# A change to a kernel

A Trainium2 kernel in raw Bass. Each change is traced through the code before it is run; then its result is given, and at the end why.

## The kernel

This version passes the check below. Parts that the changes do not touch are left out, as marked.

~~~python
from contextlib import ExitStack
import concourse.bass as bass
from concourse import mybir
F32 = mybir.dt.float32
F32R = mybir.dt.float32r
F16 = mybir.dt.float16
BF16 = mybir.dt.bfloat16
ALU = mybir.AluOpType
ACT = mybir.ActivationFunctionType
AX = mybir.AxisListType
P = 128
MASKED = -3.0e38
LN_EPS = 1e-5
LN_B_EPS = 1e-3
TINY = 1e-30
UNIT_ROWS = [(0, 1), (2,), (3,)]
NU = len(UNIT_ROWS)
PAIR_AT = {0: 0, 1: 128, 2: 0, 3: 0}
def unit_blocks(u):
    return [(i, j) for i in UNIT_ROWS[u] for j in range(i + 1)]
def hybrid_kernel(nc, x_in, a_wq, a_wk, a_wv, a_wo, b_wq, b_wk, b_wv, b_wo, gamma, beta,
                  f_win, f_bin, f_w1, f_b1, f_w2, f_b2, f_wout, f_bout, out):
    B, S, D = x_in.shape
    H, _, E = b_wq.shape
    O = a_wq.shape[0]
    M, INNER = f_w1.shape
    QB = S // P
    NT = B * QB
    OC = O // P
    HP = H // 2
    PAIRS = B * HP
    J = INNER // 2
    SLOTS = 2 * HP
    assert D == P and S == 4 * P and 2 * E == P and 2 * M == P and H * E == O
    with ExitStack() as ctx:
        def sb(name, shape, dt=F32):
            return ctx.enter_context(nc.sbuf_tensor(name, shape, dt))
        sems = {}
        def sem(name):
            if name not in sems:
                sems[name] = ctx.enter_context(nc.semaphore(name))
            return sems[name]
        def wait(eng, name, count):
            if isinstance(count, int) and count <= 0:
                return
            eng.wait_ge(sem(name), count)
        wide = [ctx.enter_context(nc.psum_tensor(f"wide{i}", [P, 2, 512], F32)) for i in range(2)]
        bank = [wide[0][:, 0, :], wide[0][:, 1, :], wide[1][:, 0, :], wide[1][:, 1, :]]
        bank += [ctx.enter_context(nc.psum_tensor(f"bank{i}", [P, 512], F32))[:, :] for i in range(4, 8)]
        ident = sb("ident", [P, P])
        ident_bf = sb("ident_bf", [P, P], BF16)
        mask_bf = sb("mask_bf", [P, P], BF16)
        rs_power = sb("rs_power", [P, QB])
        minus_one = sb("minus_one", [P, QB])
        ln_eps = sb("ln_eps", [P, QB])
        ln_b_eps = sb("ln_b_eps", [P, QB])
        gamma_sb = sb("gamma_sb", [P, P])
        beta_sb = sb("beta_sb", [P, P])
        bout_sb = sb("bout_sb", [P, P])
        win2 = sb("win2", [P, 2, M])
        wout2 = sb("wout2", [P, P])
        JA = J - 2
        w2_out = sb("w2_out", [P, J - JA, P])
        w1_2 = sb("w1_2", [P, J])
        b1_2 = sb("b1_2", [P, J])
        w2_2 = sb("w2_2", [P, J])
        b2_2 = sb("b2_2", [P, 1])
        bin_2 = sb("bin_2", [P, 1])
        qk_a = sb("qk_a", [P, P])
        vo_a = sb("vo_a", [P, P])
        wq_parts = sb("wq_parts", [P, HP, 2, P], F32R)
        wk_parts = sb("wk_parts", [P, HP, 2, P], F32R)
        wv_b_hi = sb("wv_b_hi", [P, O], F32R)
        wv_b_lo = sb("wv_b_lo", [P, O], F32R)
        wo_up = sb("wo_up", [P, HP, P])
        largest = sb("largest", [P, 1])
        largest_all = sb("largest_all", [P, 1])
        scale_up = sb("scale_up", [P, 1])
        scale_down = sb("scale_down", [P, 1])
        x_sb = sb("x_sb", [P, NT, P])
        y_res = sb("y_res", [P, NT, P])
        xt_hi = sb("xt_hi", [P, B * S], F32R)
        xt_lo = sb("xt_lo", [P, B * S], F32R)
        prob_2 = [sb(f"prob_2{u}", [P, 1024]) for u in range(NU)]
        prob_hl = [sb(f"prob_hl{u}", [P, 2048], F16) for u in range(NU)]
        prob = [prob_2[u][:, 0:512] for u in range(NU)]
        at_p_t = [prob_hl[u][:, 0:1024].bitcast(F32) for u in range(NU)]
        around = ExitStack()
        def around_heads(name, shape, dt=F32):
            return around.enter_context(nc.sbuf_tensor(name, shape, dt))
        at_x = around_heads("at_x", [P, S])
        at_g = around_heads("at_g", [P, S])
        at_v = around_heads("at_v", [P, 2, S])
        ffn_x = around_heads("ffn_x", [P, S])
        around.close()
        prob_t = [sb(f"prob_t{u}", [P, 16, P], F16) for u in range(NU)]
        q_sb = [sb(f"q_sb{k}", [P, S]) for k in range(2)]
        k_sb = [sb(f"k_sb{k}", [P, S]) for k in range(2)]
        ctx_sb = sb("ctx_sb", [P, QB, 2, E])
        ctx_t = sb("ctx_t", [P, S])
        ffn_s = sb("ffn_s", [P, S])
        ffn_g = sb("ffn_g", [P, S])
        def split_product(pe, dst, lhs_hi, lhs_lo, rhs_hi, rhs_lo, start=True, stop=True):
            pe.matmul(dst, lhs_hi, rhs_hi, start=start, stop=False)
            pe.matmul(dst, lhs_hi, rhs_lo, start=False, stop=False)
            return pe.matmul(dst, lhs_lo, rhs_hi, start=False, stop=stop)
        def scores(pe, dst, u):
            for i in UNIT_ROWS[u]:
                c, n = PAIR_AT[i], (i + 1) * P
                pe.matmul(dst[:, c:c + n], at_g[:, i * P:(i + 1) * P], at_x[:, 0:n], start=(i == UNIT_ROWS[u][0]),
                          stop=False)
            for i in UNIT_ROWS[u]:
                c = PAIR_AT[i] + i * P
                last = pe.matmul(dst[:, c:c + P], ident_bf[:, :], mask_bf[:, :], start=False,
                                 stop=(i == UNIT_ROWS[u][-1]))
            return last
        def row_maxima(dve, src, u, neg_max):
            for i in UNIT_ROWS[u]:
                c = PAIR_AT[i]
                last = dve.tensor_reduce(neg_max[:, i:i + 1], src[:, c:c + (i + 1) * P], AX.X, ALU.max,
                                         negate=True)
            return last
        def exponentials(act, src, u, neg_max, sums):
            for i in UNIT_ROWS[u]:
                c, n = PAIR_AT[i], (i + 1) * P
                last = act.activation(prob[u][:, c:c + n], src[:, c:c + n], ACT.Exp,
                                      bias=neg_max[:, i:i + 1], accum_out=sums[:, i:i + 1])
            return last
        def transposes(pe, dst, src, n):
            for k in range(n):
                last = pe.transpose(dst[:, k * P:(k + 1) * P], src[:, k * P:(k + 1) * P], ident[:, :])
            return last
        def weighted_values(pe, u, v):
            for k, (i, j) in enumerate(unit_blocks(u)):
                last = pe.matmul(UO[:, i * P:(i + 1) * P], at_p_t[u][:, k * P:(k + 1) * P], v[:, j * P:(j + 1) * P],
                                 start=(j == 0), stop=(j == i))
            return last
        def prepare_loads_scalar(act):
            for k, (dst, src) in enumerate(a_loads):
                act.dma_start(dst, src).then_inc(sem(LOADED_QK_A if k < 2 else LOADED_A), 16)
        def load_tokens(sp, *bs):
            for b in bs:
                sp.dma_start(x_sb[:, seq(b), :], x_tiles[:, seq(b), :]).then_inc(sem(f"x_in{b}"), 16)
        def prepare_loads_sync(sp):
            load_tokens(sp, 0)
            sp.wait_ge(sem("b2_zeroed"), 1)
            for dst, src in f_loads[:4]:
                sp.dma_start(dst, src).then_inc(sem(LOADED_F), 16)
            load_tokens(sp, 1)
            for dst, src in f_loads[4:]:
                sp.dma_start(dst, src).then_inc(sem(LOADED_F), 16)
            load_tokens(sp, 2)
            sp.wait_ge(sem(LOADED_A), 2 * 16)
            load_tokens(sp, 3)
            for dst, src in b_loads:
                sp.dma_start(dst, src).then_inc(sem(LOADED_B), 16)
            load_tokens(sp, *range(4, B))
        def prepare_gpsimd(pool):
            pool.memset(ident[:, :], 0.0).then_inc(sem("const_0"), 1)
            pool.memset(ident_bf[:, :], 0.0).then_inc(sem("const_0"), 1)
            pool.memset(mask_bf[:, :], 0.0).then_inc(sem("const_0"), 1)
            for m, value in ((rs_power, -0.5), (minus_one, -1.0), (ln_eps, LN_EPS), (ln_b_eps, LN_B_EPS)):
                pool.memset(m[:, :], value).then_inc(sem("const_0"), 1)
            pool.memset(b2_2[:, :], 0.0).then_inc(sem("b2_zeroed"), 1)
            pool.wait_ge(sem("const_0"), 7)
            for m in (ident, ident_bf):
                pool.affine_select(out=m[:, :], in_=m[:, :], compare_op=ALU.not_equal, fill=1.0, base=0,
                                   pattern=[[-1, P]], channel_multiplier=1).then_inc(sem("consts"), 1)
            pool.affine_select(out=mask_bf[:, :], in_=mask_bf[:, :], compare_op=ALU.is_ge, fill=MASKED, base=0,
                               pattern=[[-1, P]], channel_multiplier=1).then_inc(sem("consts"), 1)
            pool.wait_ge(sem("const_0"), 7)
            front_gpsimd(pool, -2)
            front_gpsimd(pool, -1)
        def scale_gpsimd(pool):
            pool.wait_ge(sem("largest"), 1)
            pool.partition_all_reduce(largest_all[:, :], largest[:, :], P, bass.bass_isa.ReduceOp.max)\
                .then_inc(sem("largest_all"), 1)
        def prepare_tensor(pe):
            pe.wait_ge(sem("consts"), 3)
            attn_turn_tensor(pe, 0)
            pe.wait_ge(sem(LOADED_QK_A), 2 * 16)
            for c in range(OC):
                last = pe.matmul(bank[0][:, 0:P], wq_a[:, c, :], wk_a[:, c, :], start=(c == 0), stop=(c == OC - 1))
            last.then_inc(sem("qk_a_ps"), 1)
            pe.wait_ge(sem("qk_a"), 1)
            attn_g_tensor(pe, 0)
            pe.wait_ge(sem(LOADED_A), 2 * 16)
            for c in range(OC):
                last = pe.transpose(bank[1 + c // 4][:, (c % 4) * P:(c % 4 + 1) * P], wo_a[:, c * P:(c + 1) * P],
                                    ident[:, :])
                if c % 4 == 3:
                    last.then_inc(sem("wo_a_t_ps"), 1)
            pe.wait_ge(sem("wo_a_t"), 2)
            for c in range(OC):
                last = pe.matmul(bank[7][:, 0:P], wv_a[:, c, :], wo_a_t[:, c, :], start=(c == 0), stop=(c == OC - 1))
            last.then_inc(sem("vo_a_ps"), 1)
            pe.wait_ge(sem("vo_a"), 1)
            attn_v_tensor(pe, 0)
        def prepare_scalar(act):
            attn_x_scalar(act, 0)
            act.wait_ge(sem("qk_a_ps"), 1)
            act.activation(qk_a[:, :], bank[0][:, 0:P], ACT.Copy, scale=float(O) ** -0.5).then_inc(sem("qk_a"), 1)
            attn_g_scalar(act, 0)
            act.wait_ge(sem("wo_a_t_ps"), 2)
            act.copy(wo_a_t[:, 4:8, :], bank[2][:, :]).then_inc(sem("wo_a_t"), 1)
            act.wait_ge(sem("vo_a_ps"), 1)
            act.copy(vo_a[:, :], bank[7][:, 0:P]).then_inc(sem("vo_a"), 1)
            attn_v_scalar(act, 0)
        def prepare_vector(dve):
            front_norm_vector(dve, 0)
            front_norm_vector(dve, 1)
            dve.wait_ge(sem("wo_a_t_ps"), 1)
            dve.tensor_copy(wo_a_t[:, 0:4, :], bank[1][:, :]).then_inc(sem("wo_a_t"), 1)
        def largest_vector(dve):
            dve.wait_ge(sem(LOADED_B), ALL_B)
            dve.tensor_reduce(largest[:, 0:1], wv_b[:, :, :], AX.XY, ALU.max, apply_absolute_value=True)\
                .then_inc(sem("largest"), 1)
        def split_weights_scalar(act):
            act.wait_ge(sem(LOADED_B), ALL_B)
            for w, parts in ((wq_b, wq_parts), (wk_b, wk_parts)):
                act.copy(parts[:, :, 0, :], w[:, :, :].rearrange("p (c h) e -> p c (h e)", h=2))\
                    .then_inc(sem("wqk_hi"), 1)
            act.wait_ge(sem("wv_b_scaled"), 1)
            act.copy(wv_b_hi[:, :], wv_b[:, :, :]).then_inc(sem("wv_b_hi"), 1)
        def scale_weights_vector(dve):
            dve.wait_ge(sem("largest_all"), 1)
            dve.tensor_scalar_max(scale_up[:, :], largest_all[:, :], TINY).then_inc(sem("scale_up"), 1)
            dve.wait_ge(sem("scale_up"), 1)
            dve.reciprocal(scale_down[:, :], scale_up[:, :]).then_inc(sem("scale_down"), 1)
            dve.wait_ge(sem("scale_down"), 1)
            dve.tensor_scalar(wv_b[:, :, :], wv_b[:, :, :], scale_down[:, 0:1], None, ALU.mult)\
                .then_inc(sem("wv_b_scaled"), 1)
            dve.tensor_scalar(wo_up[:, :, :], wo_b[:, :, :], scale_up[:, 0:1], None, ALU.mult)\
                .then_inc(sem("wo_up"), 1)
        def split_weights_vector(dve):
            for k, (w, parts) in enumerate(((wq_b, wq_parts), (wk_b, wk_parts))):
                dve.wait_ge(sem("wqk_hi"), k + 1)
                dve.tensor_tensor(parts[:, :, 1, :], w[:, :, :].rearrange("p (c h) e -> p c (h e)", h=2),
                                  parts[:, :, 0, :].bitcast(F32), ALU.subtract).then_inc(sem("wqk_lo"), 1)
            dve.wait_ge(sem("wv_b_hi"), 1)
            dve.wait_ge(sem("wv_b_scaled"), 1)
            dve.tensor_tensor(wv_b_lo[:, :], wv_b[:, :, :].rearrange("p h e -> p (h e)"), wv_b_hi[:, :].bitcast(F32),
                              ALU.subtract).then_inc(sem("wv_b_lo"), 1)
        class Norm:
            def __init__(self, name, eps, applied=True):
                self.name, self.eps = name, eps
                self.stats = sb(f"{name}_stats", [P, QB, 6])
                self.mean_var = sb(f"{name}_mean_var", [P, QB, 2])
                self.neg_mean = sb(f"{name}_neg_mean", [P, QB])
                self.var_eps = sb(f"{name}_var_eps", [P, QB])
                self.rstd = sb(f"{name}_rstd", [P, QB])
                if applied:
                    self.y = sb(f"{name}_y", [P, QB, P])
                self.settle = sb(f"{name}_settle", [P, 2])
            def tokens(self):
                return self.y[:, :, :].rearrange("p a d -> p (a d)")
        def norm_statistics(dve, norm, src, n):
            wait(dve, f"{norm.name}_mv", n)
            for i in range(QB):
                last = dve.bn_stats(norm.stats[:, i, :], src(i))
            last.then_inc(sem(f"{norm.name}_st"), 1)
            wait(dve, f"{norm.name}_y", n)
            wait(dve, f"{norm.name}_st", n + 1)
            dve.memset(norm.settle[:, 0:1], 0.0)
            for i in range(QB):
                last = dve.bn_aggr(norm.mean_var[:, i, :], norm.stats[:, i, :])
            last.then_inc(sem(f"{norm.name}_mv"), 1)
        def norm_apply(pool, norm, src, n, free=(), dst=None):
            name = norm.name
            wait(pool, f"{name}_mv", n + 1)
            pool.tensor_tensor(norm.neg_mean[:, :], norm.mean_var[:, :, 0], minus_one[:, :], ALU.mult)\
                .then_inc(sem(f"{name}_small"), 1)
            pool.tensor_tensor(norm.var_eps[:, :], norm.mean_var[:, :, 1], norm.eps[:, :], ALU.add)\
                .then_inc(sem(f"{name}_small"), 1)
            wait(pool, f"{name}_small", 3 * n + 2)
            pool.tensor_tensor(norm.rstd[:, :], norm.var_eps[:, :], rs_power[:, :], ALU.pow)\
                .then_inc(sem(f"{name}_small"), 1)
            for s, c in free:
                wait(pool, s, c)
            wait(pool, f"{name}_small", 3 * n + 3)
            pool.tensor_tensor(norm.settle[:, 1:2], minus_one[:, 0:1], minus_one[:, 0:1], ALU.mult)
            for i in range(QB):
                last = pool.tensor_scalar(dst(i) if dst else norm.y[:, i, :], src(i), norm.neg_mean[:, i:i + 1],
                                          norm.rstd[:, i:i + 1], ALU.add, ALU.mult)
            last.then_inc(sem(f"{name}_y"), 1)
        ffn_norm = Norm("fn", ln_eps)
        ffn_xb = sb("ffn_xb", [P, 2 * QB, P])
        x_attn = sb("x_attn", [P, QB, P])
        x_ffn = sb("x_ffn", [P, QB, P])
        x_done = sb("x_done", [P, QB, P])
        def seq(b):
            return bass.ds(b * QB, QB)
        def ffn_project_pe(pe, bk, n, before=()):
            wait(pe, f"fn_y", n + 1)
            for s, c in before:
                wait(pe, s, c)
            transposes(pe, bk, ffn_norm.tokens(), QB)\
                .then_inc(sem("f_xt_ps"), 1)
        def ffn_s_pe(pe, bk, n):
            wait(pe, "f_xt", n + 1)
            pe.matmul(bk[:, :], win2[:, :, :].rearrange("p a m -> p (a m)"), ffn_x[:, :], start=True, stop=True)\
                .then_inc(sem("f_s_ps"), 1)
        def ffn_out_pe(pe, bk, n):
            wait(pe, "f_relu", J * n + J)
            wait(pe, "f_add", JA * n + JA)
            for i in range(QB):
                t = slice(i * P, (i + 1) * P)
                pe.matmul(bk[:, t], ffn_g[:, t], wout2[:, :], start=True, stop=False)
                for j in range(JA, J):
                    last = pe.matmul(bk[:, t], ffn_relu[:, j % RELUS, t], w2_out[:, j - JA, :], start=False,
                                     stop=(j == J - 1))
            last.then_inc(sem("f_o_ps"), 1)
        def ffn_x_act(act, bk, n):
            wait(act, "f_xt_ps", n + 1)
            wait(act, "f_s_ps", n)
            act.copy(ffn_x[:, :], bk[:, :]).then_inc(sem("f_xt"), 1)
        def ffn_s_act(act, bk, n):
            wait(act, "f_s_ps", n + 1)
            wait(act, "f_relu", J * n)
            act.activation(ffn_s[:, :], bk[:, :], ACT.Identity, bias=bin_2[:, 0:1]).then_inc(sem("f_s"), 1)
        def ffn_relu_act(act, n, j):
            if j == 0:
                wait(act, "f_s", n + 1)
            if j >= RELUS:
                wait(act, "f_add", JA * n + j - RELUS + 1)
            elif (j + RELUS) >= JA:
                wait(act, "f_o_ps", n)
            else:
                wait(act, "f_add", JA * (n - 1) + j + RELUS + 1)
            act.activation(ffn_relu[:, j % RELUS, :], ffn_s[:, :], ACT.Relu, bias=b1_2[:, j:j + 1],
                           scale=w1_2[:, j:j + 1]).then_inc(sem("f_relu"), 1)
        def ffn_add_dve(dve, n, j):
            wait(dve, "f_relu", J * n + j + 1)
            if j == 0:
                wait(dve, "f_o_ps", n)
                dve.tensor_scalar(ffn_g[:, :], ffn_relu[:, 0, :], w2_2[:, 0:1], b2_2[:, 0:1], ALU.mult, ALU.add)\
                    .then_inc(sem("f_add"), 1)
            else:
                wait(dve, "f_add", JA * n + j)
                dve.scalar_tensor_tensor(out=ffn_g[:, :], in0=ffn_relu[:, j % RELUS, :], scalar=w2_2[:, j:j + 1],
                                         in1=ffn_g[:, :], op0=ALU.mult, op1=ALU.add)\
                    .then_inc(sem("f_add"), 1)
        def ffn_xb_pool(pool, n, x_written):
            wait(pool, "f_x2", n - 1)
            wait(pool, *x_written)
            pool.tensor_tensor(ffn_xb[:, n % 2 * QB:(n % 2 + 1) * QB, :], x_ffn[:, :, :], bout_sb[:, :].unsqueeze(1).broadcast_to([P, QB, P]), ALU.add)\
                .then_inc(sem("f_xb"), 1)
        def ffn_x_dve(dve, bk, n):
            wait(dve, "f_o_ps", n + 1)
            wait(dve, "f_xb", n + 1)
            dve.tensor_tensor(x_sb[:, seq(n), :], bk[:, :].rearrange("p (a d) -> p a d", d=P),
                              ffn_xb[:, n % 2 * QB:(n % 2 + 1) * QB, :], ALU.add)\
                .then_inc(sem("f_x2"), 1)
        at_norm = Norm("at", ln_eps)
        b_norm = Norm("bn", ln_eps)
        at_neg_max = sb("at_neg_max", [P, QB])
        at_sum = sb("at_sum", [P, QB])
        at_rsum = sb("at_rsum", [P, QB])
        SC, TR, GX, UO, FB = bank[0:3], bank[3:5], bank[5], bank[6], bank[7]
        def holds(step, first, last):
            return first <= step <= last
        def attn_turn_tensor(pe, b):
            wait(pe, "at_y", b + 1)
            transposes(pe, GX, at_norm.tokens(), QB).then_inc(sem("at_xt_ps"), 1)
        def attn_v_tensor(pe, b):
            wait(pe, "at_x", b + 1)
            wait(pe, "at_p", NU * (b - 1) + 1)
            for i in range(QB):
                last = pe.matmul(SC[0][:, i * P:(i + 1) * P], at_x[:, i * P:(i + 1) * P], vo_a[:, :],
                                 start=True, stop=True)
            last.then_inc(sem("at_v_ps"), 1)
        def attn_g_tensor(pe, b):
            wait(pe, "at_x", b + 1)
            pe.matmul(GX[:, :], qk_a[:, :], at_x[:, :], start=True, stop=True).then_inc(sem("at_g_ps"), 1)
        def attn_x_scalar(act, b):
            wait(act, "at_xt_ps", b + 1)
            wait(act, "at_s", NU * b)
            wait(act, "at_v_ps", b)
            act.copy(at_x[:, :], GX[:, :]).then_inc(sem("at_x"), 1)
        def attn_v_scalar(act, b):
            wait(act, "at_v_ps", b + 1)
            wait(act, "at_pv", NU * (b - 1))
            act.copy(at_v[:, b % 2, :], SC[0][:, :]).then_inc(sem("at_v"), 1)
        def attn_g_scalar(act, b):
            wait(act, "at_g_ps", b + 1)
            wait(act, "at_s", NU * b)
            act.copy(at_g[:, :], GX[:, :]).then_inc(sem("at_g"), 1)
        def front_norm_vector(dve, b):
            wait(dve, f"x_in{b}", 16)
            norm_statistics(dve, at_norm, lambda i: x_sb[:, b * QB + i, :], b)
        def front_parts(b):
            return (holds(b, -2, B - 3), holds(b, -1, B - 2), holds(b, 0, B - 1), holds(b, 1, B),
                    holds(b, 2, B + 1), holds(b, 3, B + 2))
        def front_tensor(pe, b):
# ... lines 395 to 419 left out
            if ffn_1:
                ffn_project_pe(pe, SC[2], b - 1, before=[("at_p", NU * (b + 1)) if attn_2 else ("f_s", b - 1)])
            if attn_2:
                for u in range(NU):
# ... lines 424 to 434 left out
            def relus(*js):
                if ffn_2:
                    for j in js:
                        ffn_relu_act(act, b - 2, j)
            def turned(u):
                if attn_2:
                    wait(act, "at_pt_ps", NU * b + u + 1)
                    wait(act, "at_pv", NU * (b - 1) + u + 1)
                    w = len(unit_blocks(u)) * P
                    act.copy(at_p_t[u][:, 0:w], TR[u % 2][:, 0:w]).then_inc(sem("at_pt"), 1)
# ... lines 445 to 472 left out
            def adds(*js):
                if ffn_2:
                    for j in js:
                        if j < JA:
                            ffn_add_dve(dve, b - 2, j)
# ... lines 478 to 510 left out
        def front_gpsimd(pool, b):
            norm, attn_1, attn_2, ffn_1, ffn_2, turn = front_parts(b)
            if ffn_1:
                ffn_xb_pool(pool, b - 1, ("at_x2", b))
            if turn:
                norm_apply(pool, b_norm, lambda i: x_sb[:, (b - 3) * QB + i, :], b - 3,
                           dst=lambda i: y_res[:, (b - 3) * QB + i, :])
            if norm:
                norm_apply(pool, at_norm, lambda i: x_sb[:, (b + 2) * QB + i, :], b + 2, free=[("at_xt_ps", b + 2)])
            if attn_2:
                norm_apply(pool, ffn_norm, lambda i: x_ffn[:, i, :], b, free=[("f_xt_ps", b)])
        NS = 2 * NU
        staging = ExitStack()
        def staged(name, shape):
            return staging.enter_context(nc.sbuf_tensor(name, shape, F32))
        wq_a = staged("wq_a", [P, OC, P])
        wk_a = staged("wk_a", [P, OC, P])
        wv_a = staged("wv_a", [P, OC, P])
        wo_a = staged("wo_a", [P, O])
        wq_b = staged("wq_b", [P, H, E])
        wk_b = staged("wk_b", [P, H, E])
        wv_b = staged("wv_b", [P, H, E])
        wo_b = staged("wo_b", [P, HP, P])
        wo_a_t = staged("wo_a_t", [P, OC, P])
        staging.close()
        LOADED_QK_A, LOADED_A, LOADED_B, LOADED_F = "load_qk_a", "load_a", "load_b", "load_f"
        a_loads = [(wq_a[:, :, :], a_wq.rearrange("(c p) i -> p c i", p=P)),
                   (wk_a[:, :, :], a_wk.rearrange("(c p) i -> p c i", p=P)),
                   (wo_a[:, :], a_wo),
                   (wv_a[:, :, :], a_wv.rearrange("(c p) i -> p c i", p=P))]
        b_loads = [(wq_b[:, :, :], b_wq.rearrange("h d e -> d h e")),
                   (wk_b[:, :, :], b_wk.rearrange("h d e -> d h e")),
                   (wv_b[:, :, :], b_wv.rearrange("h d e -> d h e")),
                   (wo_b[:, :, :], b_wo.rearrange("(c p) d -> p c d", p=P))]
        f_loads = [(win2[:, 0, :], f_win), (win2[:, 1, :], f_win),
                   (wout2[0:M, :], f_wout), (wout2[M:P, :], f_wout),
                   (w1_2[0:M, :], f_w1[:, 0:J]), (w1_2[M:P, :], f_w1[:, J:INNER]),
                   (b1_2[0:M, :], f_b1[:, 0:J]), (b1_2[M:P, :], f_b1[:, J:INNER]),
                   (w2_2[0:M, :], f_w2[:, 0:J]), (w2_2[M:P, :], f_w2[:, J:INNER]),
                   (bin_2[0:M, :], f_bin.rearrange("(m o) -> m o", o=1)),
                   (bin_2[M:P, :], f_bin.rearrange("(m o) -> m o", o=1)),
                   (b2_2[0:M, :], f_b2.rearrange("(m o) -> m o", o=1)),
                   (gamma_sb[:, :], gamma.rearrange("(o d) -> o d", o=1).broadcast_to([P, P])),
                   (beta_sb[:, :], beta.rearrange("(o d) -> o d", o=1).broadcast_to([P, P])),
                   (bout_sb[:, :], f_bout.rearrange("(o d) -> o d", o=1).broadcast_to([P, P]))]
        x_tiles = x_in.rearrange("b (n p) d -> p (b n) d", p=P)
        out_tiles = out.rearrange("b (n p) d -> p (b n) d", p=P)
        ALL_B, ALL_F = 16 * len(b_loads), 16 * len(f_loads)
        v_hi = sb("v_hi", [P, SLOTS * QB * P], F16)
        v_lo = sb("v_lo", [P, SLOTS * QB * P], F16)
        RELUS = 4
        ffn_relu = v_hi[:, 0:2 * RELUS * S].bitcast(F32).rearrange("p (r t) -> p r t", t=S)
        neg_max = [sb(f"neg_max{k}", [P, 2, QB]) for k in range(2)]
        sums = [sb(f"sums{k}", [P, 2, QB]) for k in range(2)]
        rsum = [sb(f"rsum{k}", [P, 2, QB]) for k in range(2)]
        QK, CT, MB, YA = bank[4], bank[5], bank[6], bank[7]
        VB = [MB, CT, YA, bank[0]]
        VSLICES = 2 * QB
        LAG = 4
        SCALE_STEP, SPLIT_STEP = 2, B
        DRAIN = 2 * HP + 3
        relu_two = sb("relu_two", [P, 2, S])
        ffn_xt = x_attn[:, :, :].rearrange("p a d -> p (a d)")
        x_beta, y_gb = at_norm.y, b_norm.y
        y_norm = Norm("yn", ln_b_eps, applied=False)
        def relu_at(b, p, s):
            if b == B and p > 0:
                k = (p - 1) * NU + s
                return (B - 2, k) if k < J else None
            c, j = (b - 2, p - 1) if p > 0 else (b - 3, J - 1)
            return (c, j) if s == 0 and 0 <= c < B and c != B - 2 else None
        def adds_at(b, p, s):
            found = []
            c, j = (b - 2, p - 2) if p > 1 else (b - 3, J - 2 + p)
            if s == 1 and 0 <= c < B and c != B - 2:
                found.append((c, j))
            k = (p - 1) * NU + s
            if b == B and 0 < k <= J:
                found.append((B - 2, k - 1))
            return found
        def leaves(b, p):
            if b == B and p == 4:
                return B - 2
            return b - 3 if p == 1 and 0 <= b - 3 < B and b - 3 != B - 2 else None
        def pair_exists(b, p):
            return 0 <= HP * b + p < PAIRS
        def earlier(b, p, n):
            return (b, p - n) if p >= n else (b - 1, p - n + HP)
        def later(b, p):
            return (b, p + 1) if p + 1 < HP else (b + 1, 0)
        def number(b, p):
            return b * HP + p
        def unit_width(u):
            return len(unit_blocks(u)) * P
        def score_banks(p, u):
            return wide[(NU * p + u) % 2]
        def v_slot_at(b, p):
            return (b % 2 * HP + p) * (QB * P)
        def v_dst(buf, b, k):
            whole = buf[:, :].rearrange("p (s r) -> p s r", r=QB * P)
            slot = b % 2 * HP + k % 2 * (HP // 2)
            return whole[:, bass.ds(slot, HP // 2), bass.ds(k // 2 * P, P)]
        def first_values_tensor(pe, k):
            wait(pe, "v_lo", k - len(VB) + 1)
            x = slice(k // 2 * P, (k // 2 + 1) * P)
            half = slice(k % 2 * 512, (k % 2 + 1) * 512)
            split_product(pe, VB[k % len(VB)], xt_hi[:, x], xt_lo[:, x], wv_b_hi[:, half], wv_b_lo[:, half])\
                .then_inc(sem("v_ps"), 1)
        def values_tensor(pe, b, p):
            n = number(b, p)
            if n < 2:
                wait(pe, "v_lo", n + VSLICES)
            wait(pe, "ctx_t", n - 1)
            x = slice((b + 1) * S + p // 2 * P, (b + 1) * S + (p // 2 + 1) * P)
            half = slice(p % 2 * 512, (p % 2 + 1) * 512)
            split_product(pe, MB, xt_hi[:, x], xt_lo[:, x], wv_b_hi[:, half], wv_b_lo[:, half])\
                .then_inc(sem("v_ps"), 1)
        def values_scalar(act, b, k, bk):
            wait(act, "v_ps", number(b, k) + 1)
            act.copy(v_dst(v_hi, b, k), bk[:, :].rearrange("p (s c) -> p s c", c=P)).then_inc(sem("v_hi"), 1)
        def values_vector(dve, b, k, bk):
            wait(dve, "v_hi", number(b, k) + 1)
            dve.tensor_tensor(v_dst(v_lo, b, k), bk[:, :].rearrange("p (s c) -> p s c", c=P), v_dst(v_hi, b, k),
                              ALU.subtract).then_inc(sem("v_lo"), 1)
        def project_tensor(pe, b, p, parts, done):
            n = number(b, p)
            wait(pe, *(("k_sb", n) if done == "q_ps" else ("q_sb", n + 1)))
            if done == "q_ps" and p == 1:
                wait(pe, "g_xt", b - 1)
            if done == "q_ps" and p == 2:
                wait(pe, "g_s", b - 1)
            if done == "q_ps" and p == 3:
                wait(pe, "g_done", b - 2)
            at = bass.ds(b * S, S)
            split_product(pe, QK, parts[:, p, 0, :], parts[:, p, 1, :], xt_hi[:, at], xt_lo[:, at])\
                .then_inc(sem(done), 1)
        def queries_scalar(act, b, p):
            n = number(b, p)
            wait(act, "q_ps", n + 1)
            wait(act, "s2", n - 1)
            act.activation(q_sb[p % 2][:, :], QK, ACT.Copy, scale=float(E) ** -0.5).then_inc(sem("q_sb"), 1)
        def keys_scalar(act, b, p):
            n = number(b, p)
            wait(act, "k_ps", n + 1)
            wait(act, "s2", n - 1)
            act.copy(k_sb[p % 2][:, :], QK).then_inc(sem("k_sb"), 1)
        def pair_scores(pe, b, p, u):
            n = number(b, p)
            if u == 0:
                wait(pe, "q_sb", n + 1)
                wait(pe, "k_sb", n + 1)
            if u == 2:
                wait(pe, "p0", n + 1)
            else:
                wait(pe, f"p{u + 1}", n)
            dst = score_banks(p, u)
            q, k = q_sb[p % 2], k_sb[p % 2]
            for i in UNIT_ROWS[u]:
                c, m = PAIR_AT[i], (i + 1) * P
                for h in range(2):
                    e = slice(h * E, (h + 1) * E)
                    pe.matmul(dst[:, h, c:c + m], q[e, i * P:(i + 1) * P], k[e, 0:m], start=(i == UNIT_ROWS[u][0]),
                              stop=False)
            for i in UNIT_ROWS[u]:
                c = PAIR_AT[i] + i * P
                for h in range(2):
                    last = pe.matmul(dst[:, h, c:c + P], ident_bf[:, :], mask_bf[:, :], start=False,
                                     stop=(i == UNIT_ROWS[u][-1]))
            last.then_inc(sem(f"s{u}"), 1)
        def pair_values(pe, b, p, u):
            n = number(b, p)
            if u == 0:
                wait(pe, "ctx", n)
            if u == 0 and p == 0:
                wait(pe, "v_lo", (b + 1) * VSLICES)
            wait(pe, f"pt_hi{u}", 16 * (n + 1))
            wait(pe, f"pt{u}", 16 * (n + 1))
            at = v_slot_at(b, p)
            m = len(unit_blocks(u))
            for h in range(2):
                for k, (i, j) in enumerate(unit_blocks(u)):
                    dst = CT[:, i * P + h * E:i * P + (h + 1) * E]
                    hi = v_hi[:, bass.ds(at + (j * P + h * E), E)]
                    lo = v_lo[:, bass.ds(at + (j * P + h * E), E)]
                    pe.matmul(dst, prob_t[u][:, h * m + k, :], hi, start=(j == 0), stop=False)
                    pe.matmul(dst, prob_t[u][:, h * m + k, :], lo, start=False, stop=False)
                    last = pe.matmul(dst, prob_t[u][:, (2 + h) * m + k, :], hi, start=False, stop=(j == i))
            last.then_inc(sem(f"pv{u}"), 1)
        def context_turn_tensor(pe, b, p):
            n = number(b, p)
            wait(pe, "ctx", n + 1)
            wait(pe, "v_lo", min(n + 2 + VSLICES, PAIRS))
            transposes(pe, MB, ctx_sb[:, :, :, :].rearrange("p a h e -> p (a h e)"), QB).then_inc(sem("ctx_t_ps"), 1)
        def output_tensor(pe, b, p):
            n = number(b, p)
            wait(pe, "ctx_t", n + 1)
            if p == 0:
                wait(pe, "y_acc", b)
            for i in range(QB):
                last = pe.matmul(YA[:, i * P:(i + 1) * P], ctx_t[:, i * P:(i + 1) * P], wo_up[:, p, :],
                                 start=(p == 0 and i == 0), stop=(p == HP - 1 and i == QB - 1))
            last.then_inc(sem("y_ps"), 1)
        def heads_tensor(pe, b, p):
            fresh = pair_exists(b, p)
            for s in range(NU):
                if fresh:
                    pair_scores(pe, b, p, s)
                old = earlier(b, p, 2 if s < LAG - NU else 1)
                if pair_exists(*old):
                    pair_values(pe, *old, (s - LAG) % NU)
                if s == 0:
                    if pair_exists(*later(b, p)):
                        project_tensor(pe, *later(b, p), wq_parts, "q_ps")
                    if pair_exists(*earlier(b, p, 3)):
                        output_tensor(pe, *earlier(b, p, 3))
                if s == 1:
                    if pair_exists(*later(b, p)):
                        project_tensor(pe, *later(b, p), wk_parts, "k_ps")
                    if pair_exists(*earlier(b, p, 2)):
                        context_turn_tensor(pe, *earlier(b, p, 2))
                if s == 2 and b < B - 1:
                    values_tensor(pe, b, p)
                if s == 2 and p == 7 and 0 <= b - 1 < B:
                    back_turn_tensor(pe, b - 1)
                if s == 2 and p == 0 and 0 <= b - 2 < B:
                    back_s_tensor(pe, b - 2)
                if s == 2 and leaves(b, p) is not None:
                    back_out_tensor(pe, leaves(b, p))
        def heads_scalar(act, b, p):
            n = number(b, p)
            for s in range(NU):
                if pair_exists(b, p):
                    wait(act, f"m{s}", n + 1)
                    wait(act, f"pl{s}", n)
                    if s == 0:
                        wait(act, "rsum", n - 1)
                    at = 0
                    for h in range(2):
                        for i in UNIT_ROWS[s]:
                            c, m = PAIR_AT[i], (i + 1) * P
                            last = act.activation(prob_2[s][:, at:at + m], score_banks(p, s)[:, h, c:c + m], ACT.Exp,
                                                  bias=neg_max[p % 2][:, h, i:i + 1],
                                                  accum_out=sums[p % 2][:, h, i:i + 1])
                            at += m
                    last.then_inc(sem(f"p{s}"), 1)
                if s == 0 and pair_exists(*later(b, p)):
                    queries_scalar(act, *later(b, p))
                if s == 1 and pair_exists(*earlier(b, p, 2)):
                    wait(act, "ctx_t_ps", n - 1)
                    wait(act, "y_ps", n - 2)
                    act.copy(ctx_t[:, :], MB[:, :]).then_inc(sem("ctx_t"), 1)
                if s == 1 and pair_exists(*later(b, p)):
                    keys_scalar(act, *later(b, p))
                if s == 2 and b < B - 1:
                    values_scalar(act, b + 1, p, MB)
                if s == 2 and p == 7 and 0 <= b - 1 < B:
                    back_xt_scalar(act, b - 1)
                if s == 2 and p == 0 and 0 <= b - 2 < B:
                    back_s_scalar(act, b - 2)
                if relu_at(b, p, s) is not None:
                    back_relu_scalar(act, *relu_at(b, p, s))
        def split_vector(dve, b, p, u):
            n = number(b, p)
            w = 2 * unit_width(u)
            wait(dve, f"p{u}", n + 1)
            wait(dve, f"pt_hi{u}", 16 * n)
            wait(dve, f"pt{u}", 16 * n)
            dve.tensor_copy(prob_hl[u][:, 0:w], prob_2[u][:, 0:w]).then_inc(sem(f"ph{u}"), 1)
        def heads_vector(dve, b, p):
            n = number(b, p)
            before = earlier(b, p, 1)
            for s in range(NU):
                if pair_exists(b, p):
                    wait(dve, f"s{s}", n + 1)
                    if s == 0:
                        wait(dve, "p2", n - 1)
                    for i in UNIT_ROWS[s]:
                        c, m = PAIR_AT[i], (i + 1) * P
                        last = dve.tensor_reduce(neg_max[p % 2][:, :, i:i + 1], score_banks(p, s)[:, :, c:c + m], AX.X,
                                                 ALU.max, negate=True)
                    last.then_inc(sem(f"m{s}"), 1)
                for c, j in adds_at(b, p, s):
                    back_add_vector(dve, c, j)
                if s == 2 and p == 3 and 0 <= b - 1 < B:
                    back_center_vector(dve, b - 1)
                if s == 2 and p == 4 and 0 <= b - 1 < B:
                    back_residual_vector(dve, b - 1)
                u = (s - 1) % NU
                if pair_exists(*(before if s == 0 else (b, p))):
                    split_vector(dve, *(before if s == 0 else (b, p)), u)
                if s == 0 and pair_exists(*before):
                    wait(dve, "p2", n)
                    wait(dve, "ctx", n - 2)
                    dve.reciprocal(rsum[(p + 1) % 2][:, :, :], sums[(p + 1) % 2][:, :, :]).then_inc(sem("rsum"), 1)
                if s == 0 and pair_exists(*earlier(b, p, 2)):
                    wait(dve, "pv2", n - 1)
                    wait(dve, "rsum", n - 1)
                    wait(dve, "ctx_t_ps", n - 2)
# ... lines 809 to 829 left out
        def heads_gpsimd(pool, b, p):
            n = number(b, p)
            if pair_exists(b, p):
                for u in range(NU):
                    w = 2 * unit_width(u)
                    wait(pool, f"ph{u}", n + 1)
                    pool.tensor_tensor(prob_hl[u][:, w:2 * w], prob_2[u][:, 0:w], prob_hl[u][:, 0:w], ALU.subtract)\
                        .then_inc(sem(f"pl{u}"), 1)
                    back_gpsimd(pool, b, p, u)
            else:
                for u in range(NU):
                    back_gpsimd(pool, b, p, u)
# ... lines 842 to 858 left out
        def back_sum_vector(dve, c):
            wait(dve, "y_ps", HP * (c + 1))
            wait(dve, "bn_y", B)
            tokens = y_res[:, seq(c), :]
            dve.tensor_tensor(tokens, YA[:, :].rearrange("p (a d) -> p a d", d=P), tokens, ALU.add)\
                .then_inc(sem("y_acc"), 1)
        def back_statistics(dve, norm, src, done, c):
            for i in range(QB):
                last = dve.bn_stats(norm.stats[:, i, :], src(i))
            last.then_inc(sem(f"{done}_st"), 1)
        def back_moments(dve, norm, done, c):
            wait(dve, f"{done}_st", c + 1)
            for i in range(QB):
                last = dve.bn_aggr(norm.mean_var[:, i, :], norm.stats[:, i, :])
            last.then_inc(sem(f"{done}_mv"), 1)
        def back_rstd_gpsimd(pool, norm, done, c):
            wait(pool, f"{done}_mv", c + 1)
            pool.tensor_tensor(norm.var_eps[:, :], norm.mean_var[:, :, 1], norm.eps[:, :], ALU.add)\
                .then_inc(sem(f"{done}_ve"), 1)
            wait(pool, f"{done}_ve", c + 1)
            pool.tensor_tensor(norm.rstd[:, :], norm.var_eps[:, :], rs_power[:, :], ALU.pow)\
                .then_inc(sem(f"{done}_rstd"), 1)
        def back_center_vector(dve, c):
            wait(dve, "gy_mv", c + 1)
            for i in range(QB):
                last = dve.scalar_tensor_tensor(out=y_gb[:, i, :], in0=y_res[:, c * QB + i, :],
                                                scalar=y_norm.mean_var[:, i, 0:1], in1=gamma_sb[:, :],
                                                op0=ALU.subtract, op1=ALU.mult)
            last.then_inc(sem("g_c"), 1)
        def back_residual_vector(dve, c):
            wait(dve, "g_c", c + 1)
            wait(dve, "gy_rstd", c + 1)
            wait(dve, "x_beta", c + 1)
            wait(dve, "g_y", 2 * c)
            for i in range(QB):
                last = dve.scalar_tensor_tensor(out=x_ffn[:, i, :], in0=y_gb[:, i, :],
                                                scalar=y_norm.rstd[:, i:i + 1], in1=x_beta[:, i, :],
                                                op0=ALU.mult, op1=ALU.add)
            last.then_inc(sem("g_x"), 1)
        def back_add_vector(dve, c, j):
            wait(dve, "g_relu", J * c + j + 1)
            if j == 0:
                wait(dve, "g_o_ps", c)
                dve.tensor_scalar(ffn_g[:, :], relu_two[:, 0, :], w2_2[:, 0:1], b2_2[:, 0:1], ALU.mult, ALU.add)\
                    .then_inc(sem("g_add"), 1)
            else:
                wait(dve, "g_add", J * c + j)
                dve.scalar_tensor_tensor(out=ffn_g[:, :], in0=relu_two[:, j % 2, :], scalar=w2_2[:, j:j + 1],
                                         in1=ffn_g[:, :], op0=ALU.mult, op1=ALU.add).then_inc(sem("g_add"), 1)
        def back_done_vector(dve, c):
            wait(dve, "g_o_ps", c + 1)
            wait(dve, "g_xb", c + 1)
            wait(dve, "stored", 16 * c)
            dve.tensor_tensor(x_done[:, :, :], QK[:, :].rearrange("p (a d) -> p a d", d=P),
                              ffn_xb[:, c % 2 * QB:(c % 2 + 1) * QB, :],
                              ALU.add).then_inc(sem("g_done"), 1)
# ... lines 915 to 945 left out
        def bank_left(b, p):
            return min(number(b, p) + 2, PAIRS)
        def back_turn_tensor(pe, c):
            wait(pe, "g_y", 2 * c + 2)
            wait(pe, "g_done", c if c == B - 1 else c - 1)
            wait(pe, "k_sb", bank_left(c + 1, 7))
            transposes(pe, QK, ffn_norm.tokens(), QB).then_inc(sem("g_xt_ps"), 1)
        def back_s_tensor(pe, c):
            wait(pe, "g_xt", c + 1)
            wait(pe, "k_sb", bank_left(c + 2, 0))
            pe.matmul(QK[:, :], win2[:, :, :].rearrange("p a m -> p (a m)"), ffn_xt, start=True, stop=True)\
                .then_inc(sem("g_s_ps"), 1)
        def back_out_tensor(pe, c):
            wait(pe, "g_add", J * c + J)
            wait(pe, "g_done", c)
            wait(pe, "g_s", min(c + 2, B) if c != B - 2 else c + 1)
            wait(pe, "k_sb", bank_left(c + 3, 1))
            for i in range(QB):
                last = pe.matmul(QK[:, i * P:(i + 1) * P], ffn_g[:, i * P:(i + 1) * P], wout2[:, :],
                                 start=True, stop=True)
            last.then_inc(sem("g_o_ps"), 1)
        def back_xt_scalar(act, c):
            wait(act, "g_xt_ps", c + 1)
            wait(act, "g_s_ps", c)
            act.copy(ffn_xt, QK[:, :]).then_inc(sem("g_xt"), 1)
        def back_s_scalar(act, c):
            wait(act, "g_s_ps", c + 1)
            wait(act, "g_relu", J * c)
            act.activation(ffn_s[:, :], QK[:, :], ACT.Identity, bias=bin_2[:, 0:1]).then_inc(sem("g_s"), 1)
        def back_relu_scalar(act, c, j):
            wait(act, "g_s", c + 1)
            wait(act, "g_add", J * c + j - 1)
            act.activation(relu_two[:, j % 2, :], ffn_s[:, :], ACT.Relu, bias=b1_2[:, j:j + 1],
                           scale=w1_2[:, j:j + 1]).then_inc(sem("g_relu"), 1)
        block = ctx.enter_context(nc.Block())
        def over_front(eng, body):
            for b in range(B + 3):
                body(eng, b)
        def over_pairs(eng, body):
            for b in range(B):
                for p in range(HP):
                    body(eng, b, p)
            for d in range(DRAIN):
                body(eng, B + d // HP, d % HP)
        @block.sync
        def _(sp):
            prepare_loads_sync(sp)
            over_pairs(sp, heads_sync)
            sp.wait_ge(sem("stored"), 16 * B)
        @block.gpsimd
        def _(pool):
            prepare_gpsimd(pool)
            pool.wait_ge(sem(LOADED_F), ALL_F)
            for b in range(B + 3):
                front_gpsimd(pool, b)
                if b == SCALE_STEP:
                    scale_gpsimd(pool)
            over_pairs(pool, heads_gpsimd)
# ... lines 1004 to 1051 left out
_INS = ['L0_attn_a_in_features', 'L0_attn_a_w_q', 'L0_attn_a_w_k', 'L0_attn_a_w_v', 'L0_attn_a_w_o',
# ... lines 1053 to 1055 left out
def kernel(**inputs):
    import numpy as np
    import concourse.bacc as bacc
    from concourse.bass_utils import run_bass_kernel_spmd
    nc = bacc.Bacc("TRN2", target_bir_lowering=False, num_devices=1)
    arrays, args = {}, []
    for name in _INS:
        a = np.ascontiguousarray(inputs[name])
        arrays[f"in_{name}"] = a
        args.append(nc.dram_tensor(f"in_{name}", a.shape, mybir.dt.from_np(a.dtype), kind="ExternalInput").ap())
    shape = inputs[_INS[0]].shape
    args.append(nc.dram_tensor("out_x", shape, F32, kind="ExternalOutput").ap())
# ... lines 1068 to 1071 left out
~~~

## The check

Each version is built for the chip and then run in the instruction-level simulator with its race detector on. The run must end, and the outputs must be finite and agree with the reference within bounds. A version can fail by a data race, a semaphore race, a deadlock, NaN or inf, wrong values, a read of memory that it has not written, or a refusal by the build. The simulator fills memory that was never written with NaN and refuses most reads of bytes that still belong to an earlier tile.

## Change 1, to the kernel above

~~~diff
--- before.py
+++ after.py
@@ -49,7 +49,7 @@
         bank += [ctx.enter_context(nc.psum_tensor(f"bank{i}", [P, 512], F32))[:, :] for i in range(4, 8)]
         ident = sb("ident", [P, P])
         ident_bf = sb("ident_bf", [P, P], BF16)
-        mask_bf = sb("mask_bf", [P, P], BF16)
+        mask_bf = sb("mask_bf", [P, P + E], BF16)
         rs_power = sb("rs_power", [P, QB])
         minus_one = sb("minus_one", [P, QB])
         ln_eps = sb("ln_eps", [P, QB])
@@ -111,7 +111,7 @@
                           stop=False)
             for i in UNIT_ROWS[u]:
                 c = PAIR_AT[i] + i * P
-                last = pe.matmul(dst[:, c:c + P], ident_bf[:, :], mask_bf[:, :], start=False,
+                last = pe.matmul(dst[:, c:c + P], ident_bf[:, :], mask_bf[:, 0:P], start=False,
                                  stop=(i == UNIT_ROWS[u][-1]))
             return last
         def row_maxima(dve, src, u, neg_max):
@@ -167,7 +167,7 @@
                 pool.affine_select(out=m[:, :], in_=m[:, :], compare_op=ALU.not_equal, fill=1.0, base=0,
                                    pattern=[[-1, P]], channel_multiplier=1).then_inc(sem("consts"), 1)
             pool.affine_select(out=mask_bf[:, :], in_=mask_bf[:, :], compare_op=ALU.is_ge, fill=MASKED, base=0,
-                               pattern=[[-1, P]], channel_multiplier=1).then_inc(sem("consts"), 1)
+                               pattern=[[-1, P + E]], channel_multiplier=1).then_inc(sem("consts"), 1)
             pool.wait_ge(sem("const_0"), 7)
             front_gpsimd(pool, -2)
             front_gpsimd(pool, -1)
@@ -673,9 +673,14 @@
                               stop=False)
             for i in UNIT_ROWS[u]:
                 c = PAIR_AT[i] + i * P
-                for h in range(2):
-                    last = pe.matmul(dst[:, h, c:c + P], ident_bf[:, :], mask_bf[:, :], start=False,
-                                     stop=(i == UNIT_ROWS[u][-1]))
+                done = i == UNIT_ROWS[u][-1]
+                for rows in range(2):
+                    out = slice(rows * E, (rows + 1) * E)
+                    n = P - rows * E
+                    for h in range(2):
+                        at = slice(h * E, (h + 1) * E)
+                        last = pe.matmul(dst[out, h, c + rows * E:c + P], ident_bf[at, at],
+                                         mask_bf[at, h * E:h * E + n], start=False, stop=done)
             last.then_inc(sem(f"s{u}"), 1)
         def pair_values(pe, b, p, u):
             n = number(b, p)
~~~

### Trace

1. Hunks in order.
 - `mask_bf` grows from `[P, P]` to `[P, P + E]`, that is 128 to 192 bf16 columns.
 - `scores` now reads `mask_bf[:, 0:P]`.
 - The `affine_select` on `mask_bf` gets the pattern `[[-1, P + E]]`.
 - In `pair_scores`, the masking matmul of 128 contraction rows and 128 output rows per head becomes two matmuls per head. Each uses `ident_bf[at, at]` and `mask_bf[at, h * E:h * E + n]` and writes `dst[out, h, c + rows * E:c + P]`. PSUM tensors `wide[0]` and `wide[1]` and semaphores `s0` to `s2` are involved. The names `done`, `out`, `n` and `at` are assigned.

2. Size and space. The assertion `2 * E == P` gives E = 64, so a row of `mask_bf` goes from 256 to 384 bytes, a growth of 128 bytes per partition. B and INNER are not printed, so an exact total cannot be formed. Later tensors shift by one amount; the `around` and `staging` overlays keep their relative places, because each is closed before the tensors that reuse it are allocated. Nothing printed turns on an absolute address, and the growth is small.

3. Who writes the new columns 128 to 191? `pool.memset(mask_bf[:, :], 0.0)` takes the whole tensor, so all 192 columns are zeroed. It increments `const_0`, and `pool.wait_ge(sem("const_0"), 7)` comes before the select; the seven increments are three memsets plus four from the loop. The select reads and writes `mask_bf[:, :]`, 192 wide, with a 192-count pattern, so the shapes agree. It then raises `consts`; `pe.wait_ge(sem("consts"), 3)` in `prepare_tensor` needs both identities and the mask, so all of it has landed before PE reads any mask column.

4. Contents. The select's value is p - j; where it is at least 0 the zero stays, and elsewhere MASKED is filled. Thus mask[p, j] is 0 for j <= p and -3.0e38 for j > p, and columns 128 to 191 are MASKED in every partition. `scores` with columns 0 to 127 sees the mask it saw before.

5. The new products by hand.
 - rows = 0, h = 0: stationary identity [0:64, 0:64], moving mask [0:64, 0:128], output partitions 0 to 63, columns c to c+127. Output (m, j) is mask[m, j], MASKED for j > m.
 - rows = 0, h = 1: identity [64:128, 64:128], mask [64:128, 64:192], same output rows. Output (m, j) is mask[64+m, 64+j], MASKED exactly when j > m. The last column is 191, inside 192; this is what the widening serves.
 - rows = 1, h = 0: mask [0:64, 0:64] to partitions 64 to 127, columns c+64 to c+127. Output row 64+m and column 64+j is masked when j > m, which is the causal triangle.
 - rows = 1, h = 1: mask [64:128, 64:128], same triangle.
 Does the lower-left 64 by 64 block lose something by having no matmul? There the row is at least 64 and the column below 64, so the old addend was zero. Values are the same.

6. Shapes in each matmul: output [64, n], stationary [64, 64], moving [64, n], with n = 128 or 64. The stationary and moving operands both start at partition 0 or 64, and the output at 0 or 64. The Trainium skill's TensorE page takes the row tile from the operands' start and the column tile from the output's start, at multiples of 32, so the pair (0, 64) or (64, 0) is allowed. Offset `h * E` is 128 bytes in bf16, aligned.

7. Do matmuls from different row tiles now meet in one PSUM bank? The PSUM page says this collides. `dst[:, h, :]` is 512 fp32, one bank per h. The score matmuls use `q[e, ...]` with e the half h, so row tile h writes bank h. The masks use `at` from the same h, so row tile 0 still writes only bank 0 of the pair and row tile 1 only bank 1. The two `rows` values are different column tiles on disjoint partitions of one bank, which that page allows. After the group PE goes to `CT`, `QK`, `YA` or `MB` work, or to the next unit in the other `wide` (parity of 3p + u alternates; at p = 7, u = 2 it is 23 and the next pair starts at 0). These are other banks.

8. Accumulation bits. For u = 0, i = 0 starts at columns 0 to 127 in both banks, with all 128 partitions; i = 1 adds columns 128 to 383 without start. The masks go to c = 0 and c = 256, inside written columns. For u = 1, c = 256 within 0 to 383; for u = 2, c = 384 within 0 to 511. All mask matmuls have start False, so they add where the bits are set in each quadrant. `done` is True for both row halves of the last i: is the second half after a stop a fault? The skill gives the stop flag no observable effect, and each half stops its own quadrants once. Row 0 of unit 0 has no stop of its own, but the i = 1 masks cover the same bank and quadrants.

9. Completion. `last` is rows = 1, h = 1, and its `then_inc` raises `s{u}` once per unit, so counts for `wait(dve, f"s{s}", n + 1)` hold. Is the row tile 0 matmul just before surely done? The TensorE page states matmuls complete in program order, so one increment on the last covers them.

10. Names. `n = P - rows * E` overwrites `n = number(b, p)`, but both `wait` groups using it stand above, and below only `last.then_inc` follows. `out` and `at` are local to `pair_scores`; `out_tiles` uses the outer `out`. `m` is not reused later. No wait was removed; the reuse waits `p0` and `p{u + 1}` precede every write.

11. Weighing. No fault found. The riskiest new access is `mask_bf[64:128, 64:192]`; the line `mask_bf = sb("mask_bf", [P, P + E], BF16)` together with the full-width memset and select closes it. The row-tile question closes on `at` following h as `e` does. Some doubt is left for how the builder treats 64 by 64 tiles. The forecast is that the version passes.

Verdict before the run: it passes the check (chance of passing: 90 in 100).

### Result

The version passed the check. It also gave the right result on a Trainium2 chip.

## Why change 1 passed

A near version failed with a data race:

~~~text
RaceCondition: Serialization hazard (Pool instruction with Q7 core 4 reading SBUF partitions 64-79 then Pool instruction with Q7 core 0 reading SBUF partitions 64-79): the earlier instruction is Pool instruction #17 and engine Pool is only synchronized with Pool instructions through #12 when the current instruction issues; two Q7 cores both reading, or both writing, the same 16 SBUF partitions at the same time can corrupt data and hang the Pool engine (seen on trn2 hardware). Make the Pool engine wait for the earlier instruction's completion before it issues the current one.
Earlier instruction:
[cut]
~~~

From that version to this one (the hunks that bear on the fault; 3 others are left out):

~~~diff
--- before.py
+++ after.py
@@ -50,6 +50,5 @@
         ident = sb("ident", [P, P])
         ident_bf = sb("ident_bf", [P, P], BF16)
-        mask_bf = sb("mask_bf", [P, P], BF16)
-        mask_half = sb("mask_half", [P, P], BF16)
+        mask_bf = sb("mask_bf", [P, P + E], BF16)
         rs_power = sb("rs_power", [P, QB])
         minus_one = sb("minus_one", [P, QB])
@@ -161,19 +160,14 @@
             pool.memset(ident_bf[:, :], 0.0).then_inc(sem("const_0"), 1)
             pool.memset(mask_bf[:, :], 0.0).then_inc(sem("const_0"), 1)
-            pool.memset(mask_half[:, :], 0.0).then_inc(sem("const_0"), 1)
             for m, value in ((rs_power, -0.5), (minus_one, -1.0), (ln_eps, LN_EPS), (ln_b_eps, LN_B_EPS)):
                 pool.memset(m[:, :], value).then_inc(sem("const_0"), 1)
             pool.memset(b2_2[:, :], 0.0).then_inc(sem("b2_zeroed"), 1)
-            pool.wait_ge(sem("const_0"), 8)
+            pool.wait_ge(sem("const_0"), 7)
             for m in (ident, ident_bf):
                 pool.affine_select(out=m[:, :], in_=m[:, :], compare_op=ALU.not_equal, fill=1.0, base=0,
                                    pattern=[[-1, P]], channel_multiplier=1).then_inc(sem("consts"), 1)
             pool.affine_select(out=mask_bf[:, :], in_=mask_bf[:, :], compare_op=ALU.is_ge, fill=MASKED, base=0,
-                               pattern=[[-1, P]], channel_multiplier=1).then_inc(sem("consts"), 1)
-            for half in range(2):
-                rows = slice(half * E, (half + 1) * E)
-                pool.affine_select(out=mask_half[rows, :], in_=mask_half[rows, :], compare_op=ALU.is_ge, fill=MASKED,
-                                   base=0, pattern=[[-1, P]], channel_multiplier=1).then_inc(sem("consts"), 1)
-            pool.wait_ge(sem("const_0"), 8)
+                               pattern=[[-1, P + E]], channel_multiplier=1).then_inc(sem("consts"), 1)
+            pool.wait_ge(sem("const_0"), 7)
             front_gpsimd(pool, -2)
             front_gpsimd(pool, -1)
@@ -682,10 +675,11 @@
                 c = PAIR_AT[i] + i * P
                 done = i == UNIT_ROWS[u][-1]
-                for rows, cols in HALVES:
+                for rows in range(2):
+                    out = slice(rows * E, (rows + 1) * E)
+                    n = P - rows * E
                     for h in range(2):
                         at = slice(h * E, (h + 1) * E)
-                        at_col = c + (0 if rows == 0 else E)
-                        last = pe.matmul(dst[rows * E:(rows + 1) * E, h, at_col:at_col + cols],
-                                         ident_bf[at, h * E:(h + 1) * E], mask_half[at, 0:cols], start=False, stop=done)
+                        last = pe.matmul(dst[out, h, c + rows * E:c + P], ident_bf[at, at],
+                                         mask_bf[at, h * E:h * E + n], start=False, stop=done)
             last.then_inc(sem(f"s{u}"), 1)
         def pair_values(pe, b, p, u):
~~~

It passes because one select over all 128 partitions builds every mask that the 64-row matmuls read. For h = 1, `mask_bf[at, h * E:h * E + n]` takes partitions 64 to 127 from column 64 on: value 64 + m - (64 + j) = m - j, the same triangle as h = 0. The last column is 191, which `mask_bf = sb("mask_bf", [P, P + E], BF16)` and `pattern=[[-1, P + E]]` supply.

The near version instead filled `mask_half[rows, :]` with one select per half. Its second half starts at partition 64, and the Q7 cores of a Pool compute instruction count from the operand's start, so core 0 serves partitions 64-79. Full-height instructions give those to core 4. The message names that pair of cores; the earlier one, #17, is likely the `mask_bf` select, since Pool was synchronized only through #12 and the selects have no wait between them.

Here the three selects all start at partition 0, as do the `front_gpsimd` operands whose declarations are printed, so each core keeps its own partitions. `pe.wait_ge(sem("consts"), 3)` covers PE.

The trace in hindsight. The forecast was right. Steps 3 to 5 decided it: the memset and select cover all 192 columns, and the four products reproduce the old mask. Step 7 closed the bank question, since row tile h writes only bank h of the pair. The trace never looked at which Q7 core serves which partitions in neighbouring Pool selects, the very place where the near version broke; the full-height select happens to answer it. The result settles step 11's doubt about 64 by 64 tiles: they build, simulate and gave the right result on the chip.

To carry over. When a Pool-built constant is reshaped for half-height matmuls, check the start partition of each Pool instruction against its unsynchronized neighbours: a start at 64 puts other Q7 cores on the partitions that a start at 0 gives to cores 4 to 7.
